# Second output-projection chunk of batch 0 prepared at the tail of the attention block instead of at the start of the projection and routing block

A Trainium2 kernel in raw Bass, reviewed for correctness before it was run.

## The reference

~~~python
import numpy as np
import jax
import jax.numpy as jnp
def _softmax(x, axis=-1):
    return jax.nn.softmax(x, axis=axis)
def _gelu(x):
    return jax.nn.gelu(x, approximate=True)
def _silu(x):
    return jax.nn.silu(x)
def _sigmoid(x):
    return jax.nn.sigmoid(x)
def _layernorm(x, axis=-1, eps=1e-05):
    m = jnp.mean(x, axis=axis, keepdims=True)
    v = jnp.var(x, axis=axis, keepdims=True)
    return (x - m) / jnp.sqrt(v + eps)
def _scatter_add(tgt, idx, src, axis=0):
    return tgt.at[idx].add(src)
def _segment_sum(src, seg, n):
    return jax.ops.segment_sum(src, seg, n)
kernel_name = 'mk_seq_preln_d1_jaxref_r4_326486'
def setup_inputs(seed: int=0):
    np.random.seed(seed)
    _w = jnp.asarray
    def _L0_attn_setup():
        import jax, jax.numpy as jnp
        import numpy as np
        H = 16
        HD = 128
        BS = 64
        SEL = 8
        WIN = 64
        BASE = 10000.0
        def _rope(t):
            n, hd = (t.shape[1], t.shape[-1])
            half = hd // 2
            inv = 1.0 / BASE ** (jnp.arange(half, dtype=jnp.float32) / half)
            th = jnp.arange(n, dtype=jnp.float32)[:, None] * inv[None, :]
            cos = jnp.cos(th)[None, :, None, :]
            sin = jnp.sin(th)[None, :, None, :]
            t1, t2 = (t[..., :half], t[..., half:])
            return jnp.concatenate([t1 * cos - t2 * sin, t1 * sin + t2 * cos], axis=-1)
        def _nsa_forward(x, Wq, Wk, Wv, Wg, Wo):
            b, n, d = x.shape
            nb = n // BS
            scale = HD ** (-0.5)
            q = (x @ Wq).reshape(b, n, H, HD)
            k = (x @ Wk).reshape(b, n, H, HD)
            v = (x @ Wv).reshape(b, n, H, HD)
            g = jax.nn.sigmoid(x @ Wg)
            g_cmp, g_slc, g_swa = jnp.split(g, 3, axis=-1)
            q = _rope(q)
            k = _rope(k)
            idx = jnp.arange(n)
            k_cmp = k.reshape(b, nb, BS, H, HD).mean(axis=2)
            v_cmp = v.reshape(b, nb, BS, H, HD).mean(axis=2)
            s_cmp = jnp.einsum('bnhd,bmhd->bhnm', q, k_cmp) * scale
            blk_end = (jnp.arange(nb) + 1) * BS - 1
            cmp_mask = idx[:, None] >= blk_end[None, :]
            p_cmp = jax.nn.softmax(jnp.where(cmp_mask[None, None], s_cmp, -1e+30), axis=-1)
            p_cmp = p_cmp * cmp_mask.any(-1)[None, None, :, None]
            o_cmp = jnp.einsum('bhnm,bmhd->bnhd', p_cmp, v_cmp)
            cur_blk = jax.nn.one_hot(idx // BS, nb, dtype=jnp.float32)
            imp = p_cmp + 2.0 * cur_blk[None, None]
            sel = jax.lax.top_k(imp, SEL)[1]
            blk_sel = jax.nn.one_hot(sel, nb).sum(-2) > 0
            causal = idx[:, None] >= idx[None, :]
            slc_mask = blk_sel[..., idx // BS] & causal[None, None]
            s_full = jnp.einsum('bnhd,bmhd->bhnm', q, k) * scale
            p_slc = jax.nn.softmax(jnp.where(slc_mask, s_full, -1e+30), axis=-1)
            o_slc = jnp.einsum('bhnm,bmhd->bnhd', p_slc, v)
            swa_mask = causal & (idx[:, None] - idx[None, :] <= WIN)
            p_swa = jax.nn.softmax(jnp.where(swa_mask[None, None], s_full, -1e+30), axis=-1)
            o_swa = jnp.einsum('bhnm,bmhd->bnhd', p_swa, v)
            o = o_cmp * g_cmp[..., None] + o_slc * g_slc[..., None] + o_swa * g_swa[..., None]
            return o.reshape(b, n, H * HD) @ Wo
        key = jax.random.key(seed)
        ks = jax.random.split(key, 6)
        B, N, D = (2, 256, 512)
        std = 0.02
        return {'x': jax.random.normal(ks[0], (B, N, D), jnp.float32), 'Wq': jax.random.normal(ks[1], (D, H * HD), jnp.float32) * std, 'Wk': jax.random.normal(ks[2], (D, H * HD), jnp.float32) * std, 'Wv': jax.random.normal(ks[3], (D, H * HD), jnp.float32) * std, 'Wg': jax.random.normal(ks[4], (D, 3 * H), jnp.float32) * std, 'Wo': jax.random.normal(ks[5], (H * HD, D), jnp.float32) * std}
    _L0_attn_in = _L0_attn_setup()
    def _L0_ffn_setup():
        import jax, jax.numpy as jnp
        import numpy as np
        B, S, D = (4, 1024, 512)
        DFF = 4 * D
        CAPACITY = 0.125
        K = int(CAPACITY * S)
        key = jax.random.key(seed)
        ks = jax.random.split(key, 8)
        sc = 1.0 / np.sqrt(D)
        return {'x': jax.random.normal(ks[0], (B, S, D), dtype=jnp.float32), 'W_r': jax.random.normal(ks[1], (D, 1), dtype=jnp.float32) * sc, 'b_r': jnp.zeros((1,), dtype=jnp.float32), 'W1': jax.random.normal(ks[2], (D, DFF), dtype=jnp.float32) * sc, 'b1': jnp.zeros((DFF,), dtype=jnp.float32), 'W2': jax.random.normal(ks[3], (DFF, D), dtype=jnp.float32) * (1.0 / np.sqrt(DFF)), 'b2': jnp.zeros((D,), dtype=jnp.float32), 'position_ids': jnp.arange(B * S, dtype=jnp.int64 if jax.config.jax_enable_x64 else jnp.int32).reshape(B, S), 'cache_position': jnp.arange(S, dtype=jnp.int64 if jax.config.jax_enable_x64 else jnp.int32)}
    _L0_ffn_in = _L0_ffn_setup()
    _d = {'L0_attn_x': _L0_attn_in['x'], 'L0_attn_Wq': _L0_attn_in['Wq'], 'L0_attn_Wk': _L0_attn_in['Wk'], 'L0_attn_Wv': _L0_attn_in['Wv'], 'L0_attn_Wg': _L0_attn_in['Wg'], 'L0_attn_Wo': _L0_attn_in['Wo'], 'L0_ffn_W_r': _L0_ffn_in['W_r'], 'L0_ffn_b_r': _L0_ffn_in['b_r'], 'L0_ffn_W1': _L0_ffn_in['W1'], 'L0_ffn_b1': _L0_ffn_in['b1'], 'L0_ffn_W2': _L0_ffn_in['W2'], 'L0_ffn_b2': _L0_ffn_in['b2'], 'L0_ffn_position_ids': _L0_ffn_in['position_ids'], 'L0_ffn_cache_position': _L0_ffn_in['cache_position']}
    _x0 = _d['L0_attn_x']
    _d['L0_attn_x'] = jax.random.normal(jax.random.fold_in(jax.random.key(seed), 1), (8, 512, 512), dtype=_x0.dtype)
    del _x0
    return _d
def reference(L0_attn_x, L0_attn_Wq, L0_attn_Wk, L0_attn_Wv, L0_attn_Wg, L0_attn_Wo, L0_ffn_W_r, L0_ffn_b_r, L0_ffn_W1, L0_ffn_b1, L0_ffn_W2, L0_ffn_b2, L0_ffn_position_ids, L0_ffn_cache_position):
    def _L0_attn_ref(x, Wq, Wk, Wv, Wg, Wo):
        import jax, jax.numpy as jnp
        import numpy as np
        H = 16
        HD = 128
        BS = 64
        SEL = 8
        WIN = 64
        BASE = 10000.0
        def _rope(t):
            n, hd = (t.shape[1], t.shape[-1])
            half = hd // 2
            inv = 1.0 / BASE ** (jnp.arange(half, dtype=jnp.float32) / half)
            th = jnp.arange(n, dtype=jnp.float32)[:, None] * inv[None, :]
            cos = jnp.cos(th)[None, :, None, :]
            sin = jnp.sin(th)[None, :, None, :]
            t1, t2 = (t[..., :half], t[..., half:])
            return jnp.concatenate([t1 * cos - t2 * sin, t1 * sin + t2 * cos], axis=-1)
        def _nsa_forward(x, Wq, Wk, Wv, Wg, Wo):
            b, n, d = x.shape
            nb = n // BS
            scale = HD ** (-0.5)
            q = (x @ Wq).reshape(b, n, H, HD)
            k = (x @ Wk).reshape(b, n, H, HD)
            v = (x @ Wv).reshape(b, n, H, HD)
            g = jax.nn.sigmoid(x @ Wg)
            g_cmp, g_slc, g_swa = jnp.split(g, 3, axis=-1)
            q = _rope(q)
            k = _rope(k)
            idx = jnp.arange(n)
            k_cmp = k.reshape(b, nb, BS, H, HD).mean(axis=2)
            v_cmp = v.reshape(b, nb, BS, H, HD).mean(axis=2)
            s_cmp = jnp.einsum('bnhd,bmhd->bhnm', q, k_cmp) * scale
            blk_end = (jnp.arange(nb) + 1) * BS - 1
            cmp_mask = idx[:, None] >= blk_end[None, :]
            p_cmp = jax.nn.softmax(jnp.where(cmp_mask[None, None], s_cmp, -1e+30), axis=-1)
            p_cmp = p_cmp * cmp_mask.any(-1)[None, None, :, None]
            o_cmp = jnp.einsum('bhnm,bmhd->bnhd', p_cmp, v_cmp)
            cur_blk = jax.nn.one_hot(idx // BS, nb, dtype=jnp.float32)
            imp = p_cmp + 2.0 * cur_blk[None, None]
            sel = jax.lax.top_k(imp, SEL)[1]
            blk_sel = jax.nn.one_hot(sel, nb).sum(-2) > 0
            causal = idx[:, None] >= idx[None, :]
            slc_mask = blk_sel[..., idx // BS] & causal[None, None]
            s_full = jnp.einsum('bnhd,bmhd->bhnm', q, k) * scale
            p_slc = jax.nn.softmax(jnp.where(slc_mask, s_full, -1e+30), axis=-1)
            o_slc = jnp.einsum('bhnm,bmhd->bnhd', p_slc, v)
            swa_mask = causal & (idx[:, None] - idx[None, :] <= WIN)
            p_swa = jax.nn.softmax(jnp.where(swa_mask[None, None], s_full, -1e+30), axis=-1)
            o_swa = jnp.einsum('bhnm,bmhd->bnhd', p_swa, v)
            o = o_cmp * g_cmp[..., None] + o_slc * g_slc[..., None] + o_swa * g_swa[..., None]
            return o.reshape(b, n, H * HD) @ Wo
        return _nsa_forward(x, Wq, Wk, Wv, Wg, Wo)
    def _L0_ffn_ref(x, W_r, b_r, W1, b1, W2, b2, position_ids, cache_position):
        import jax, jax.numpy as jnp
        import numpy as np
        B, S, D = (4, 1024, 512)
        DFF = 4 * D
        CAPACITY = 0.125
        K = int(CAPACITY * S)
        b, s, d = x.shape
        weights = jnp.einsum('bsd,do->bso', x, W_r).squeeze(-1) + b_r
        topk_vals, topk_idx = jax.lax.top_k(weights, K)
        threshold = topk_vals[:, -1]
        sel_mask = weights > threshold[:, None]
        xg = jnp.take_along_axis(x, topk_idx[..., None], axis=1)
        h = jax.nn.gelu(jnp.einsum('bkd,df->bkf', xg, W1) + b1)
        blk = jnp.einsum('bkf,fd->bkd', h, W2) + b2
        gate = (topk_vals > threshold[:, None]).astype(x.dtype)
        wg = jnp.take_along_axis(weights, topk_idx, axis=1)
        vals = blk * (wg * gate)[..., None]
        bidx = jnp.arange(b)[:, None]
        processed = jnp.zeros_like(x).at[bidx, topk_idx].add(vals)
        return processed + x * (~sel_mask)[..., None].astype(x.dtype)
    x = L0_attn_x
    x = x + _L0_attn_ref(_layernorm(x, axis=-1), L0_attn_Wq, L0_attn_Wk, L0_attn_Wv, L0_attn_Wg, L0_attn_Wo)
    x = x + _L0_ffn_ref(_layernorm(x, axis=-1), L0_ffn_W_r, L0_ffn_b_r, L0_ffn_W1, L0_ffn_b1, L0_ffn_W2, L0_ffn_b2, L0_ffn_position_ids, L0_ffn_cache_position)
    return x
_drawn_inputs = setup_inputs
def setup_inputs(seed=0):
    import zlib
    import numpy as np
    out = dict(_drawn_inputs(seed))
    spreads = {'L0_ffn_b1': (0.0, 0.288), 'L0_ffn_b2': (0.0, 0.1)}
    factors = {}
    for name, (base, spread) in spreads.items():
        noise = np.random.default_rng([zlib.crc32(name.encode()), seed]).standard_normal(out[name].shape)
        drawn = base * np.exp(spread * noise) if base else spread * noise
        out[name] = jnp.asarray(drawn.astype(out[name].dtype))
    for name, factor in factors.items():
        out[name] = (out[name] * factor).astype(out[name].dtype)
    return out
~~~

## The kernel before

This version passed the check below.

Parts that the change does not touch are left out, as marked.

~~~python
import numpy as np
import concourse.bass as bass
from concourse import mybir
from concourse.alu_op_type import AluOpType as ALU
B, N, D = 8, 512, 512
H, HD = 16, 128
BS = 64
NB = N // BS
WIN = 64
DFF = 4 * 512
KTOP = int(0.125 * 1024)
EPS = 1e-5
NEG = -1e30
P = 128
T = N // P
C = D // P
FT = DFF // P
EARLY = 4
BASE = 10000.0
F32, F32R = mybir.dt.float32, mybir.dt.float32r
ACT = mybir.ActivationFunctionType
AX = mybir.AxisListType
E1OFF = [0, 128, 384, 768]
E1W = 1280
PTOFF = [0, 512, 896, 1152]
PTQ0 = [0, 128, 256, 256]
PTW = 1408
# ... lines 28 to 50 left out
MISC = {}
# ... lines 52 to 55 left out
MISCW = _at
# ... lines 57 to 68 left out
def build(nc, x, wq, wk, wv, wg, wo, wr, br, w1, b1, w2, b2, rope_d, misc_d, late_d, out):
# ... lines 70 to 76 left out
    banks = [nc.alloc_psum_tensor(f"bank{i}", [P, 512], F32) for i in range(8)]
    o_dram = nc.dram_tensor("o_scratch", [H * B, P, N], F32, kind="Internal").ap()
# ... lines 79 to 81 left out
    normalise(nc, phase, banks, misc, m, gates, xt_hi, xt_lo, x, wg, misc_d)
    chunks = Chunks(nc, Region(nc, xt_at), banks, wo, o_dram)
    attend(nc, phase, banks, m, gates, xt_hi, xt_lo, wq, wk, wv, rope_d, o_dram, chunks)
    project_and_route(nc, xt_at, chunks, banks, m, late_d, x, wr, br, w1, b1, w2, b2, out)
def normalise(nc, phase, banks, misc, m, gates, xt_hi, xt_lo, x, wg, misc_d):
    r = Region(nc, phase)
# ... lines 88 to 101 left out
    S = nc.alloc_semaphore
# ... lines 103 to 108 left out
    NSTAT, NG = 4 + 4 + 1 + 6, T + 1
    def steps(eng, body):
        body(0, 0, True, False, False)
        body(1, 1, True, True, False)
# ... lines 113 to 117 left out
    with nc.Block() as block:
# ... lines 119 to 128 left out
        @block.gpsimd
        def _(pool):
            nc.gpsimd.memset(wg_raw[:], 0.0).then_inc(wg_zeroed, 1)
            pool.wait_ge(wg_split, 1)
            nc.gpsimd.tensor_tensor(wg_lo[:], wg_raw[:], f32(wg_hi[:]), ALU.subtract).then_inc(wg_split, 1)
        @block.vector
        def _(dve):
# ... lines 136 to 176 left out
            dve.wait_ge(misc_loaded, 16)
            steps(dve, body)
        @block.scalar
        def _(act):
            def body(i, s, stat, split, gate):
# ... lines 182 to 194 left out
                if stat:
                    act.wait_ge(stat_step, i * NSTAT + NSTAT)
                    for t in range(T):
                        nc.scalar.activation(z[:, t], xin[:, s, t], ACT.Identity, bias=minus[:, t:t + 1],
                                             scale=y[:, t:t + 1]).then_inc(z_ready, 1)
            steps(act, body)
        @block.tensor
        def _(pe):
# ... lines 203 to 224 left out
            pe.wait_ge(wg_split, 2)
            steps(pe, body)
def attend(nc, phase, banks, m, gates, xt_hi, xt_lo, wq, wk, wv, rope_d, o_dram, chunks):
    r = Region(nc, phase)
# ... lines 229 to 257 left out
    S = nc.alloc_semaphore
# ... lines 259 to 277 left out
    NC = T + 3 + 4
    w_dram = [w.rearrange("(c p) n -> p c n", p=P) for w in (wq, wk, wv)]
    QB = [4, 5, 5]
    def steps(eng, body, start=lambda h: None, projections_done=lambda: None, spare=lambda: None):
        start(0)
        body(0, 0, True, False, False, False)
# ... lines 284 to 286 left out
        with eng.Fori(1, H) as h:
            body(h * B - 1, B - 1, True, True, True, h)
            start(h)
            with eng.Fori(0, B - 1) as b:
                body(h * B + b, b, True, True, True, False)
        body(H * B - 1, B - 1, True, True, True, False)
        projections_done()
        body(H * B, None, False, True, True, False)
        spare()
        body(H * B + 1, None, False, False, True, False)
    with nc.Block() as block:
        @block.sync
        def _(sp):
            def load_weights(h):
                for k in range(3):
                    if not isinstance(h, int):
                        sp.wait_ge(w_split[k], h * 2)
                    sp.dma_start(w_raw[k][:], w_dram[k][:, :, bass.ds(h * HD, HD)]).then_inc(w_loaded[k], 16)
            def swap(u, k):
                sp.wait_ge(evacuated[k], u + 1)
                sp.dma_start(s_swap[k][0:64, :], s_full[k][64:128, :]).then_inc(swapped[k], 16)
                sp.dma_start(s_swap[k][64:128, :], s_full[k][0:64, :]).then_inc(swapped[k], 16)
            def body(u, b, project, score, end, split):
                if split is not False:
                    load_weights(split)
                if project:
                    swap(u, 0)
                    swap(u, 1)
                if end:
                    sp.wait_ge(out_evacuated, u)
                    sp.dma_start(o_dram[bass.ds(u - 2, 1)].rearrange("o p n -> p (o n)"), o_sb[:]).then_inc(out_slot_free, 16)
            load_weights(0)
            sp.dma_start(rope[:].rearrange("p a n -> p (a n)"), rope_d).then_inc(rope_loaded, 16)
            def load_chunks():
                sp.wait_ge(projected[2], H * B)
                chunks.load_first(sp, 0)
            steps(sp, body, projections_done=load_chunks)
            sp.wait_ge(out_slot_free, 16 + 16 * H * B)
        @block.gpsimd
        def _(pool):
            def turn_cos(u, k):
                pool.wait_ge(evacuated[k], u + 1)
                nc.gpsimd.tensor_tensor(cosed[k][:], s_full[k][:], rope[:, 0, :], ALU.mult).then_inc(cos_done[k], 1)
            def turn_sin(u, k):
                pool.wait_ge(swapped[k], u * 32 + 32)
                nc.gpsimd.tensor_tensor(s_swap[k][:], s_swap[k][:], rope[:, 1, :], ALU.mult).then_inc(sin_done[k], 1)
                pool.wait_ge(cos_done[k], u + 1)
                pool.wait_ge(sin_done[k], u + 1)
                nc.gpsimd.tensor_tensor(s_full[k][:], cosed[k][:], s_swap[k][:], ALU.add).then_inc(roped[k], 1)
            def low(u, k):
                pool.wait_ge(hi_done[k], u + 1)
                nc.gpsimd.tensor_tensor(qk_lo[k][:], s_full[k][:], f32(qk_hi[k][:]), ALU.subtract).then_inc(lo_done[k], 1)
            def body(u, b, project, score, end, split):
                if project:
                    for part in (turn_cos, turn_sin, low):
                        for k in range(2):
                            part(u, k)
            nc.gpsimd.memset(o_sb[:], 0.0).then_inc(out_slot_free, 16)
            nc.gpsimd.memset(neg1[:], 0.0).then_inc(out_evacuated, 1)
            pool.wait_ge(rope_loaded, 16)
            steps(pool, body, spare=lambda: chunks.low(pool, 0, 0, 1))
        @block.tensor
        def _(pe):
            head = [0]
            def project_one(u, b, k, h2):
                n = 0
                for c in range(C):
                    for w, v in ((w_hi, xt_hi), (w_hi, xt_lo), (w_lo, xt_hi)):
                        last = nc.tensor.matmul(banks[QB[k]][:, :], w[k][:, c, :], v[:, bass.ds(b, 1), c, :],
                                                start=(n == 0), stop=(n == 3 * C - 1))
                        n += 1
                last.then_inc(projected[k], 1)
            def body(u, b, project, score, end, split):
                first = isinstance(u, int) and u < 1
                if project:
                    pe.wait_ge(w_split[0], head[0] * 2 + 2)
                    project_one(u, b, 0, None)
                    pe.wait_ge(w_split[1], head[0] * 2 + 2)
                    if not first:
                        pe.wait_ge(evacuated[2], u)
                    project_one(u, b, 1, None)
                if score:
                    pe.wait_ge(lo_done[0], u)
                    pe.wait_ge(lo_done[1], u)
                    for t in range(T):
                        w = max(256, (t + 1) * P)
                        if end:
                            pe.wait_ge(window_masked, (u - 2) * T + t + 1)
                        for n, (x, v) in enumerate(((qk_hi[0], qk_hi[1]), (qk_hi[0], qk_lo[1]), (qk_lo[0], qk_hi[1]))):
                            last = nc.tensor.matmul(banks[t][:, 0:w], x[:, t * P:(t + 1) * P], v[:, 0:w], start=(n == 0), stop=(n == 2))
                        last.then_inc(scores_ready, 1)
                if end:
                    pe.wait_ge(out_evacuated, u - 1)
                    pe.wait_ge(v_lo_done, u - 1)
                    if project:
                        pe.wait_ge(evacuated[0], u + 1)
                    pe.wait_ge(probs_ready, (u - 2) * T + T)
                    for bank, js in ((6, (0,)), (7, (1,)), (4, (2, 3))):
# ... lines 385 to 416 left out
            def first_chunk():
                pe.wait_ge(window_masked, H * B * T)
                chunks.multiply(pe, 0, 0, first=True)
            pe.wait_ge(zeros_set, 2)
            steps(pe, body, start, spare=first_chunk)
        @block.scalar
        def _(act):
# ... lines 424 to 449 left out
                        else:
                            nc.scalar.activation(pt_hi[:, PTOFF[2]:PTOFF[2] + 256], banks[4][:, 0:256], ACT.Copy)
                            nc.scalar.activation(pt_hi[:, PTW - P:PTW], banks[4][:, 256:384], ACT.Copy).then_inc(pt_hi_done, 1)
                if score:
                    for t in range(T):
                        w = (t + 1) * P
                        act.wait_ge(negmax, u)
                        nc.scalar.activation(e1[:, E1OFF[t]:E1OFF[t] + w], banks[t][:, 0:w], ACT.Exp, bias=neg1[:, t:t + 1],
                                             accum_out=sums[:, 1, t:t + 1]).then_inc(exp_full, 1)
                if project:
                    high(u, 0)
                    high(u, 1)
                    if score:
                        act.wait_ge(v_transposed, u)
                    evacuate(u, 2)
                if score:
                    act.wait_ge(negmax2, u)
                    for t in range(T):
                        lo = WIN if t == 0 else 0
                        nc.scalar.activation(e2[:, t, lo:], e2[:, t, lo:], ACT.Exp, bias=neg2[:, t:t + 1],
                                             accum_out=sums[:, 2, t:t + 1]).then_inc(exp_win, 1)
                        if t == 0:
                            act.wait_ge(cmp_step, (u - 1) * NC + T + 3)
                            nc.scalar.activation(sc[:], sc2[:], ACT.Exp).then_inc(exp_cmp, 1)
                if end:
                    act.wait_ge(out_ready, u - 1)
                    act.wait_ge(out_slot_free, (u - 2) * 16 + 16)
                    nc.scalar.activation(o_sb[:], banks[6][:, :], ACT.Copy).then_inc(out_evacuated, 1)
                if score:
                    act.wait_ge(v_transposed, u)
                    nc.scalar.activation(v_hi[:].rearrange("p t d -> p (t d)"), banks[7][:, :], ACT.Copy).then_inc(v_hi_done, 1)
                if split is not False:
                    split_weights(split, 2)
            for k in range(3):
                split_weights(0, k)
            steps(act, body, spare=lambda: chunks.high_first(act, 0))
        @block.vector
        def _(dve):
            def split_weights(h, k):
                dve.wait_ge(w_split[k], h * 2 + 1)
                nc.vector.tensor_tensor(w_lo[k][:], w_raw[k][:], f32(w_hi[k][:]), ALU.subtract).then_inc(w_split[k], 1)
            def mix(t):
                nb = 2 * (t + 1)
                e = e1[:, E1OFF[t]:E1OFF[t] + nb * BS].rearrange("p (n s) -> p n s", s=BS)
                nc.vector.scalar_tensor_tensor(out=e, in0=e, scalar=coef[:, 1, t:t + 1],
                                               in1=cb[:, t, 0:nb].rearrange("p (n o) -> p n o", o=1).to_broadcast([P, nb, BS]),
                                               op0=ALU.mult, op1=ALU.add).then_inc(mixed, 1)
            def mix_window(v, t):
                lo = WIN if t == 0 else 0
                dve.wait_ge(mixed, v * T + t + 1)
                e = e1[:, E1OFF[t] + t * P - WIN + lo:E1OFF[t] + (t + 1) * P]
                nc.vector.scalar_tensor_tensor(out=e, in0=e2[:, t, lo:], scalar=coef[:, 2, t:t + 1], in1=e,
                                               op0=ALU.mult, op1=ALU.add).then_inc(probs_ready, 1)
            def body(u, b, project, score, end, split):
                v = u - 1
                if score:
                    for t in range(T):
                        diagonal = banks[t][:, t * P:(t + 1) * P]
                        dve.wait_ge(scores_ready, v * T + t + 1)
                        if t:
                            nc.vector.reduce_max(neg_before[:, t:t + 1], banks[t][:, 0:t * P], AX.X, negate=True).then_inc(masked, 1)
                        else:
                            nc.vector.memset(neg_before[:, 0:1], 3e38).then_inc(masked, 1)
                        nc.vector.tensor_tensor_reduce(out=diagonal, in0=diagonal, in1=m("causal"), scale=1.0, scalar=-3e38,
                                                       op0=ALU.add, op1=ALU.max, accum_out=max1[:, t:t + 1]).then_inc(masked, 1)
                    dve.wait_ge(masked, v * 2 * T + 2 * T)
                    nc.vector.scalar_tensor_tensor(out=neg1[:], in0=max1[:], scalar=-1.0, in1=neg_before[:],
                                                   op0=ALU.mult, op1=ALU.min).then_inc(negmax, 1)
                if end:
                    for g in range(3):
                        w = (512, 384, 384)[g]
                        dve.wait_ge(pt_hi_done, (u - 2) * 3 + g + 1)
                        if g < 2:
# ... lines 523 to 555 left out
                    dve.wait_ge(exp_cmp, v + 1)
                    nc.vector.reduce_sum(sums[:, 0, :], sc[:], AX.X).then_inc(cmp_step, 1)
                    dve.wait_ge(cmp_step, v * NC + T + 4)
                    nc.vector.reciprocal(coef[:, 0:2], sums[:, 0:2]).then_inc(cmp_step, 1)
                    dve.wait_ge(cmp_step, v * NC + T + 5)
                    nc.vector.tensor_tensor(coef[:, 0:2], coef[:, 0:2], gates[:, bass.ds(v, 1), 0:2].rearrange("p o r t -> p (o r) t"),
                                            ALU.mult).then_inc(cmp_step, 1)
                    dve.wait_ge(cmp_step, v * NC + T + 6)
                    nc.vector.tensor_tensor(cb[:], sc[:], coef[:, 0, :].rearrange("p (t o) -> p t o", o=1).to_broadcast([P, T, NB]),
                                            ALU.mult).then_inc(cmp_step, 1)
                    dve.wait_ge(cmp_step, v * NC + T + 7)
                    for t in range(T):
                        mix(t)
                        if t == 1:
                            dve.wait_ge(exp_win, v * T + T)
                            nc.vector.reciprocal(coef[:, 2], sums[:, 2]).then_inc(win_step, 1)
                        if t == 1:
                            dve.wait_ge(v_hi_done, v + 1)
                            nc.vector.tensor_tensor(v_lo[:].rearrange("p t d -> p (t d)"), banks[7][:, :],
                                                            f32(v_hi[:].rearrange("p t d -> p (t d)")), ALU.subtract).then_inc(v_lo_done, 1)
                        if t == 2:
                            dve.wait_ge(win_step, v * 2 + 1)
                            nc.vector.tensor_tensor(coef[:, 2], coef[:, 2], gates[:, bass.ds(v, 1), 2].rearrange("p o t -> p (o t)"),
                                                    ALU.mult).then_inc(win_step, 1)
                    dve.wait_ge(win_step, v * 2 + 2)
                    for t in range(T):
                        mix_window(v, t)
                if split is not False:
                    split_weights(split, 2)
            nc.vector.memset(f32(pt_hi[:, PTOFF[3]:PTOFF[3] + P]), 0.0).then_inc(zeros_set, 1)
            nc.vector.memset(f32(pt_lo[:, PTOFF[3]:PTOFF[3] + P]), 0.0).then_inc(zeros_set, 1)
            nc.vector.memset(sc[:], 0.0).then_inc(zeros_set, 1)
            dve.wait_ge(zeros_set, 3)
            for k in range(3):
                split_weights(0, k)
            steps(dve, body, spare=lambda: chunks.low_wo(dve, 0))
class Chunks:
    def __init__(self, nc, r, banks, wo, o_dram):
        self.nc, self.banks = nc, banks
        self.G = 4
        self.K = H // self.G
        self.wo_hi, self.wo_lo = r("wo_hi", [P, H, D], F32R), r("wo_lo", [P, H, D], F32R)
        self.o_raw = [r(f"o_raw{s}", [P, self.G, N]) for s in range(2)]
        self.o_hi, self.o_lo = [None, None], [None, None]
        for s in range(2):
            self.o_hi[s], self.o_lo[s] = r(f"o_hi{s}", [P, self.G, N], F32R), r(f"o_lo{s}", [P, self.G, N], F32R)
        self.end = r.at
        self.o_v = o_dram.rearrange("(h b) p n -> p h b n", b=B)
        self.wo_v = wo.rearrange("(k g p) d -> k p g d", p=P, g=self.G)
        S = nc.alloc_semaphore
        self.raw_loaded = [S("raw_loaded0"), S("raw_loaded1")]
        self.hi_split, self.lo_split, self.chunk_used = S("hi_split"), S("lo_split"), S("chunk_used")
        self.acc_ready, self.x1_ready = S("acc_ready"), S("x1_ready")
        self.wo_hi_split, self.wo_lo_split = S("wo_hi_split"), S("wo_lo_split")
    def load_first(self, sp, k):
        if k:
            sp.wait_ge(self.wo_lo_split, k)
        sp.dma_start(self.o_raw[0][:], self.wo_v[k]).then_inc(self.raw_loaded[0], 16)
        if k:
            sp.wait_ge(self.lo_split, k)
        sp.dma_start(self.o_raw[1][:], self.o_v[:, k * self.G:(k + 1) * self.G, 0, :]).then_inc(self.raw_loaded[1], 16)
    def high_first(self, act, k):
        act.wait_ge(self.raw_loaded[0], k * 16 + 16)
        self.nc.scalar.activation(self.wo_hi[:, k * self.G:(k + 1) * self.G, :], self.o_raw[0][:], ACT.Copy).then_inc(self.wo_hi_split, 1)
        act.wait_ge(self.raw_loaded[1], k * 16 + 16)
        if k >= 2:
            act.wait_ge(self.chunk_used, k + 1)
        self.nc.scalar.activation(self.o_hi[k % 2][:], self.o_raw[1][:], ACT.Copy).then_inc(self.hi_split, 1)
    def low_wo(self, dve, k):
        dve.wait_ge(self.wo_hi_split, k + 1)
        self.nc.vector.tensor_tensor(self.wo_lo[:, k * self.G:(k + 1) * self.G, :], self.o_raw[0][:],
                                     f32(self.wo_hi[:, k * self.G:(k + 1) * self.G, :]), ALU.subtract).then_inc(self.wo_lo_split, 1)
    def low(self, pool, b, k, slot):
        pool.wait_ge(self.hi_split, b * self.K + k + 1)
        self.nc.gpsimd.tensor_tensor(self.o_lo[k % 2][:], self.o_raw[slot][:], f32(self.o_hi[k % 2][:]),
                                     ALU.subtract).then_inc(self.lo_split, 1)
# ... lines 632 to 648 left out
def project_and_route(nc, at, chunks, banks, m, late_d, x, wr, br, w1, b1, w2, b2, out):
    r = Region(nc, chunks.end)
    zsel_hi = r("zsel_hi", [P, C, B * P], F32R)
    zsel_lo = r("zsel_lo", [P, C, B * P], F32R)
    place = r("place", [P, B, N], F32R)
    weight = r("weight", [P, B, T])
    base_dram = nc.dram_tensor("base_scratch", [B, P, T, D], F32, kind="Internal").ap()
    G, K, wo_hi, wo_lo = chunks.G, chunks.K, chunks.wo_hi, chunks.wo_lo
    o_raw, o_hi, o_lo, o_v = chunks.o_raw, chunks.o_hi, chunks.o_lo, chunks.o_v
    raw_loaded, hi_split, lo_split, chunk_used = chunks.raw_loaded, chunks.hi_split, chunks.lo_split, chunks.chunk_used
    wo_lo_split = chunks.wo_lo_split
    xin = r("xin2", [P, T, D])
    x1 = r("x1", [P, T, D])
# ... lines 662 to 673 left out
    S = nc.alloc_semaphore
    small_loaded = S("small_loaded")
    x_loaded, acc_ready, x1_ready = S("x2_loaded"), chunks.acc_ready, chunks.x1_ready
    step, sd_ready, z2_ready = S("route_step"), S("sd2_ready"), S("z2_ready")
    diag_ready, row_ready, sel_ready, slot_ready = S("diag_ready"), S("row_ready"), S("sel_ready"), S("slot_ready")
    onehot_ready, zsel_ready, place_ready = S("onehot_ready"), S("zsel_ready"), S("place_ready")
    zsel_hi_done, zsel_lo_done, place_done = S("zsel_hi_done"), S("zsel_lo_done"), S("place_done")
    base_ready, base_stored = S("base_ready"), S("base_stored")
    NS = 4 + 4 + 1 + 5 + T + 1 + 1 + T + 1 + 3 + 1
    def batches(eng, body):
        with eng.Fori(0, B - 1) as b:
            body(b, True)
        body(B - 1, False)
    def wait_used(eng):
        eng.wait_ge(chunk_used, B * K + 2)
    ex_sync, ex_gpsimd, ex_scalar, ex_tensor, ex_vector = experts(
        nc, at, banks, zsel_hi, zsel_lo, place, weight, base_dram, (wait_used, zsel_lo_done, place_done, base_stored),
        w1, b1, w2, b2, out)
    with nc.Block() as block:
        @block.sync
        def _(sp):
            def load_o(b, k):
                sp.wait_ge(lo_split, b * K + k - 1)
                sp.dma_start(o_raw[k % 2][:], o_v[:, k * G:(k + 1) * G, bass.ds(b, 1), :].rearrange("p g o n -> p (g o) n"))\
                    .then_inc(raw_loaded[k % 2], 16)
            def load_x(b):
                sp.wait_ge(x1_ready, b * T + 1)
                sp.dma_start(xin[:], x[bass.ds(b, 1)].rearrange("o (t p) d -> p (o t) d", p=P)).then_inc(x_loaded, 16)
            def body(b, more):
                if more:
                    for k in range(K):
                        load_o(b + 1, k)
                        if k == 1:
                            load_x(b + 1)
                else:
                    for f in range(EARLY):
                        first(f)
                sp.wait_ge(base_ready, b * T + T)
                sp.dma_start(base_dram[bass.ds(b, 1)].rearrange("o p t d -> p (o t) d"), x1[:]).then_inc(base_stored, 16)
            for k in range(1, K):
                chunks.load_first(sp, k)
                if k == 1:
                    sp.dma_start(wr_all[:], wr.rearrange("d o -> o d").to_broadcast([P, D])).then_inc(small_loaded, 16)
                    sp.dma_start(late[:], late_d).then_inc(small_loaded, 16)
                    sp.dma_start(br_all[:], br.rearrange("(o d) -> o d", o=1).to_broadcast([P, 1])).then_inc(small_loaded, 16)
            sp.wait_ge(wo_lo_split, K)
            load_x(0)
            first, rest = ex_sync(sp)
            batches(sp, body)
            rest()
        @block.scalar
        def _(act):
            def high(b, k):
                act.wait_ge(raw_loaded[k % 2], b * 32 + (k // 2) * 16 + 48)
                act.wait_ge(chunk_used, b * K + k + 1)
                nc.scalar.activation(o_hi[k % 2][:], o_raw[k % 2][:], ACT.Copy).then_inc(hi_split, 1)
            def body(b, more):
                if more:
                    high(b + 1, 0)
                    high(b + 1, 1)
                else:
                    first(-1)
                act.wait_ge(step, b * NS + 9)
                nc.scalar.activation(sd[:], ve[:], ACT.Sqrt).then_inc(sd_ready, 1)
                if more:
                    high(b + 1, 2)
                    high(b + 1, 3)
                else:
                    for f in range(EARLY):
                        first(f)
                act.wait_ge(zsel_ready, b + 1)
                nc.scalar.activation(zsel_hi[:, :, bass.ds(b * P, P)], banks[6][:, :].rearrange("p (c s) -> p c s", c=C),
                                     ACT.Copy).then_inc(zsel_hi_done, 1)
                act.wait_ge(place_ready, b + 1)
                nc.scalar.activation(place[:, bass.ds(b, 1), :], banks[7][:, :], ACT.Copy).then_inc(place_done, 1)
            for k in range(1, K):
                chunks.high_first(act, k)
            first, rest = ex_scalar(act)
            batches(act, body)
            rest()
        @block.gpsimd
        def _(pool):
            nc.gpsimd.memset(y[:], 0.0).then_inc(chunk_used, 1)
            nc.gpsimd.memset(yy[:], 0.0).then_inc(chunk_used, 1)
            nc.gpsimd.memset(sd[:], 0.0).then_inc(x1_ready, 1)
            nc.gpsimd.memset(ve[:], 0.0).then_inc(base_stored, 16)
            for k in range(1, K):
                chunks.low(pool, 0, k, 1)
            with pool.Fori(0, B - 1) as b:
                for k in range(K):
                    chunks.low(pool, b + 1, k, k % 2)
            first, rest = ex_gpsimd(pool)
            for f in range(EARLY):
                first(f)
            rest()
        @block.tensor
        def _(pe):
            def body(b, more):
                if more:
                    chunks.multiply(pe, b + 1, 0)
                else:
                    pe.wait_ge(x1_ready, B * T + 1)
                    first(0)
                pe.wait_ge(diag_ready, b * T + T)
                nc.tensor.matmul(banks[4 if more else 6][:, :], ones, diag[:], start=True, stop=True).then_inc(row_ready, 1)
                if more:
                    chunks.multiply(pe, b + 1, 1)
                else:
                    first(1)
                pe.wait_ge(sel_ready, b + 1)
                nc.tensor.matmul(banks[5 if more else 6][:, 0:T], before, sel[:], start=True, stop=False)
                nc.tensor.matmul(banks[5 if more else 6][:, 0:T], ones, selcum[:], start=False, stop=True).then_inc(slot_ready, 1)
                if more:
                    chunks.multiply(pe, b + 1, 2)
                else:
                    first(2)
                pe.wait_ge(onehot_ready, b * T + T)
                for c in range(C):
                    for t in range(T):
                        last = nc.tensor.matmul(banks[6][:, c * P:(c + 1) * P], z2[:, t, c * P:(c + 1) * P], onehot[:, t, :],
                                                start=(t == 0), stop=(t == T - 1))
                last.then_inc(zsel_ready, 1)
                for t in range(T):
                    last = nc.tensor.transpose(banks[7][:, t * P:(t + 1) * P], onehot[:, t, :], m("ident"))
                last.then_inc(place_ready, 1)
                if more:
                    chunks.multiply(pe, b + 1, 3)
                else:
                    first(3)
            for k in range(1, K):
                chunks.multiply(pe, 0, k, first=True)
            first, rest = ex_tensor(pe)
            batches(pe, body)
            rest()
        @block.vector
        def _(dve):
# ... lines 810 to 860 left out
                    v.tensor_scalar(diag[:, t * P:(t + 1) * P], m("ident"), wcol[:, t:t + 1], None, ALU.mult).then_inc(diag_ready, 1)
                if not more:
                    first(1)
                dve.wait_ge(row_ready, b + 1)
                for t in range(T):
                    after()
                    did(v.tensor_scalar(junk[:], banks[4 if more else 6][:, :], wcol[:, t:t + 1], None, ALU.is_ge, ALU.add,
                                        accum_out=count[:, t:t + 1]))
                after()
                did(v.tensor_scalar(sel[:], count[:], float(KTOP), None, ALU.is_lt))
                after()
                did(v.tensor_copy(selcum[:, 1:2], sel[:, 0:1]))
                v.tensor_scalar(unsel[:], sel[:], -1.0, 1.0, ALU.mult, ALU.add).then_inc(step, 1)
                at[0] += 1
                after()
                did(v.tensor_tensor(selcum[:, 2:3], selcum[:, 1:2], sel[:, 1:2], ALU.add))
                after()
                v.tensor_tensor(selcum[:, 3:4], selcum[:, 2:3], sel[:, 2:3], ALU.add).then_inc(sel_ready, 1)
                if not more:
                    first(2)
                for t in range(T):
                    v.scalar_tensor_tensor(out=x1[:, t], in0=z2[:, t], scalar=unsel[:, t:t + 1], in1=x1[:, t],
                                           op0=ALU.mult, op1=ALU.add).then_inc(base_ready, 1)
                dve.wait_ge(slot_ready, b + 1)
                did(v.tensor_copy(slot_sb[:], banks[5 if more else 6][:, 0:T]))
                after()
                for t in range(T):
                    v.tensor_scalar(onehot[:, t], slots, slot_sb[:, t:t + 1], sel[:, t:t + 1],
                                    ALU.is_equal, ALU.mult).then_inc(onehot_ready, 1)
                if not more:
                    first(3)
                dve.wait_ge(zsel_hi_done, b + 1)
                v.tensor_tensor(zsel_lo[:, :, bass.ds(b * P, P)], banks[6][:, :].rearrange("p (c s) -> p c s", c=C),
                                f32(zsel_hi[:, :, bass.ds(b * P, P)]), ALU.subtract).then_inc(zsel_lo_done, 1)
                assert at[0] == NS, (at[0], NS)
            v.memset(selcum[:], 0.0)
            for k in range(1, K):
                chunks.low_wo(dve, k)
            first, rest = ex_vector(dve)
            batches(dve, body)
            rest()
def experts(nc, at, banks, zsel_hi, zsel_lo, place, weight, base_dram, routed, w1, b1, w2, b2, out):
    wait_used, zsel_lo_done, place_done, base_stored = routed
    r = Region(nc, at)
    GB = 4
    NG = B // GB
    w1_raw, w2_raw = ([r(f"{n}{s}", [P, 512]) for s in range(2)] for n in ("w1_raw", "w2_raw"))
    w1_hi, w1_lo, w2_hi, w2_lo = ([r(f"{n}{s}", [P, 512], F32R) for s in range(2)] for n in ("w1_hi", "w1_lo", "w2_hi", "w2_lo"))
    b1_sb = r("b1_sb", [P, FT])
    b2_all = r("b2_all", [P, D])
    hid = [r(f"hid{s}", [P, GB * P]) for s in range(2)]
    hid_hi = [r(f"hid_hi{s}", [P, GB * P], F32R) for s in range(2)]
    hid_lo = [r(f"hid_lo{s}", [P, GB * P], F32R) for s in range(2)]
    ff = r("ff", [P, GB, D])
    ff_hi, ff_lo = r("ff_hi", [P, GB, D], F32R), r("ff_lo", [P, GB, D], F32R)
    NBASE = 4
    base = [r(f"base{s}", [P, T, D]) for s in range(NBASE)]
    assert r.at <= nc.sbuf_usable_end, r.at
    w1_v = w1.rearrange("(c p) f -> p c f", p=P)
    w2_v = w2.rearrange("(f p) d -> f p d", p=P)
    S = nc.alloc_semaphore
    bias_loaded = S("bias_loaded")
    w_loaded = [S("w12_loaded0"), S("w12_loaded1")]
    w1_hi_done, w1_lo_done, w2_hi_done, w2_lo_done = S("w1_hi_done"), S("w1_lo_done"), S("w2_hi_done"), S("w2_lo_done")
    hid_ready, gelu_done, hid_hi_done, hid_lo_done = S("hid_ready"), S("gelu_done"), S("hid_hi_done"), S("hid_lo_done")
    step_done, ffacc_ready, ff_ready = S("step_done"), S("ffacc_ready"), S("ff_ready")
    ff_hi_done, ff_lo_done = S("ff_hi_done"), S("ff_lo_done")
    spread_ready, final_ready = S("spread_ready"), S("final_ready")
    base_loaded = [S(f"base_loaded{s}") for s in range(NBASE)]
    stored = [S(f"stored{s}") for s in range(NBASE)]
    def spread_bank(n):
        return 6 + n % 2 if n < GB * T else 4 + n % T
    def early(f, body):
# ... lines 934 to 944 left out
    def sync(sp):
# ... lines 946 to 999 left out
        return first, rest
    def gpsimd(pool):
        def low(pair, s, f, first, last):
            for raw, hi, lo, hi_done, lo_done in ((w1_raw, w1_hi, w1_lo, w1_hi_done, w1_lo_done),
                                                  (w2_raw, w2_hi, w2_lo, w2_hi_done, w2_lo_done)):
                pool.wait_ge(hi_done, pair * 2 + s + 1)
                nc.gpsimd.tensor_tensor(lo[s][:], raw[s][:], f32(hi[s][:]), ALU.subtract).then_inc(lo_done, 1)
        def rest():
            for g in range(NG):
                tiles(pool, g, low)
        return lambda f: early(f, low), rest
    def scalar(act):
        def high(which, pair, s):
# ... lines 1013 to 1048 left out
    def tensor(pe):
# ... lines 1050 to 1088 left out
        def first(f):
            if f == 0:
                pe.wait_ge(zsel_lo_done, GB)
                hidden(0, 0, 0)
            early(f, lambda *at: step(0, *at))
        def rest():
            tiles(pe, 0, lambda *at: step(0, *at))
            tiles(pe, 1, lambda *at: step(1, *at))
            for b in range(GB, B):
                for t in range(T):
                    spread(b, t)
        return first, rest
    def vector(dve):
        def low(pair, s, f, first, last):
            dve.wait_ge(hid_hi_done, pair * 2 + s + 1)
            nc.vector.tensor_tensor(hid_lo[s][:], hid[s][:], f32(hid_hi[s][:]), ALU.subtract).then_inc(hid_lo_done, 1)
# ... lines 1105 to 1121 left out
        def low_and_final(pair, s, f, first, last):
            low(pair, s, f, first, last)
            if first:
                for q in range(GB):
# ... lines 1126 to 1128 left out
        def rest():
            dve.wait_ge(bias_loaded, 32)
            tiles(dve, 0, low)
            rows(0)
            tiles(dve, 1, low_and_final)
            rows(1)
            low_rows(1, 0)
            for q in range(GB):
                if q + 1 < GB:
                    low_rows(1, q + 1)
                for t in range(T):
                    final(GB + q, t)
        return lambda f: early(f, low), rest
    return sync, gpsimd, scalar, tensor, vector
_INS = ["L0_attn_x", "L0_attn_Wq", "L0_attn_Wk", "L0_attn_Wv", "L0_attn_Wg", "L0_attn_Wo", "L0_ffn_W_r", "L0_ffn_b_r",
# ... lines 1144 to 1149 left out
def kernel(**inputs):
# ... lines 1151 to 1154 left out
    for name, a in given(inputs).items():
        arrays[f"in_{name}"] = a
        args.append(nc.dram_tensor(f"in_{name}", a.shape, mybir.dt.from_np(a.dtype), kind="ExternalInput").ap())
    out = nc.dram_tensor("out", (B, N, D), F32, kind="ExternalOutput").ap()
# ... lines 1159 to 1162 left out
~~~

## The change

The output projection of batch 0 works through four chunks of `Wo` and of the attention output, and chunk 0 is already loaded, split and multiplied while attention drains. This change also brings chunk 1's loads and its high/low splits forward into that tail. The DMA runs in the `spare` slot, and the ScalarE, VectorE and GpSimd splits run after the last attention step. The projection block then starts its preparation loops at chunk 2, so TensorE finds chunk 1 ready when the block opens.

~~~diff
--- before.py
+++ after.py
@@ -319,9 +319,9 @@
             sp.dma_start(rope[:].rearrange("p a n -> p (a n)"), rope_d).then_inc(rope_loaded, 16)
             def load_chunks():
                 sp.wait_ge(projected[2], H * B)
                 chunks.load_first(sp, 0)
-            steps(sp, body, projections_done=load_chunks)
+            steps(sp, body, projections_done=load_chunks, spare=lambda: chunks.load_first(sp, 1))
             sp.wait_ge(out_slot_free, 16 + 16 * H * B)
         @block.gpsimd
         def _(pool):
             def turn_cos(u, k):
@@ -344,8 +344,9 @@
             nc.gpsimd.memset(o_sb[:], 0.0).then_inc(out_slot_free, 16)
             nc.gpsimd.memset(neg1[:], 0.0).then_inc(out_evacuated, 1)
             pool.wait_ge(rope_loaded, 16)
             steps(pool, body, spare=lambda: chunks.low(pool, 0, 0, 1))
+            chunks.low(pool, 0, 1, 1)
         @block.tensor
         def _(pe):
             head = [0]
             def project_one(u, b, k, h2):
@@ -482,8 +483,9 @@
                     split_weights(split, 2)
             for k in range(3):
                 split_weights(0, k)
             steps(act, body, spare=lambda: chunks.high_first(act, 0))
+            chunks.high_first(act, 1)
         @block.vector
         def _(dve):
             def split_weights(h, k):
                 dve.wait_ge(w_split[k], h * 2 + 1)
@@ -588,8 +590,9 @@
             dve.wait_ge(zeros_set, 3)
             for k in range(3):
                 split_weights(0, k)
             steps(dve, body, spare=lambda: chunks.low_wo(dve, 0))
+            chunks.low_wo(dve, 1)
 class Chunks:
     def __init__(self, nc, r, banks, wo, o_dram):
         self.nc, self.banks = nc, banks
         self.G = 4
@@ -709,11 +712,11 @@
                     for f in range(EARLY):
                         first(f)
                 sp.wait_ge(base_ready, b * T + T)
                 sp.dma_start(base_dram[bass.ds(b, 1)].rearrange("o p t d -> p (o t) d"), x1[:]).then_inc(base_stored, 16)
-            for k in range(1, K):
+            for k in range(2, K):
                 chunks.load_first(sp, k)
-                if k == 1:
+                if k == 2:
                     sp.dma_start(wr_all[:], wr.rearrange("d o -> o d").to_broadcast([P, D])).then_inc(small_loaded, 16)
                     sp.dma_start(late[:], late_d).then_inc(small_loaded, 16)
                     sp.dma_start(br_all[:], br.rearrange("(o d) -> o d", o=1).to_broadcast([P, 1])).then_inc(small_loaded, 16)
             sp.wait_ge(wo_lo_split, K)
@@ -745,9 +748,9 @@
                 nc.scalar.activation(zsel_hi[:, :, bass.ds(b * P, P)], banks[6][:, :].rearrange("p (c s) -> p c s", c=C),
                                      ACT.Copy).then_inc(zsel_hi_done, 1)
                 act.wait_ge(place_ready, b + 1)
                 nc.scalar.activation(place[:, bass.ds(b, 1), :], banks[7][:, :], ACT.Copy).then_inc(place_done, 1)
-            for k in range(1, K):
+            for k in range(2, K):
                 chunks.high_first(act, k)
             first, rest = ex_scalar(act)
             batches(act, body)
             rest()
@@ -756,9 +759,9 @@
             nc.gpsimd.memset(y[:], 0.0).then_inc(chunk_used, 1)
             nc.gpsimd.memset(yy[:], 0.0).then_inc(chunk_used, 1)
             nc.gpsimd.memset(sd[:], 0.0).then_inc(x1_ready, 1)
             nc.gpsimd.memset(ve[:], 0.0).then_inc(base_stored, 16)
-            for k in range(1, K):
+            for k in range(2, K):
                 chunks.low(pool, 0, k, 1)
             with pool.Fori(0, B - 1) as b:
                 for k in range(K):
                     chunks.low(pool, b + 1, k, k % 2)
@@ -893,9 +896,9 @@
                 v.tensor_tensor(zsel_lo[:, :, bass.ds(b * P, P)], banks[6][:, :].rearrange("p (c s) -> p c s", c=C),
                                 f32(zsel_hi[:, :, bass.ds(b * P, P)]), ALU.subtract).then_inc(zsel_lo_done, 1)
                 assert at[0] == NS, (at[0], NS)
             v.memset(selcum[:], 0.0)
-            for k in range(1, K):
+            for k in range(2, K):
                 chunks.low_wo(dve, k)
             first, rest = ex_vector(dve)
             batches(dve, body)
             rest()
~~~

## The check

The check is the build for the chip, then a run in the instruction-level simulator with its race detector on. The run must end, and the outputs must be finite and agree with the reference within bounds. The ways it can end:

A. it passes
B. a data race: two accesses to the same memory (SBUF, PSUM or DRAM) that nothing orders, a PSUM bank conflict among them
C. a semaphore race: a wait that different increments can meet, or an increment or clear that is not ordered with a wait and can change what the wait sees
D. deadlock or hang: instructions wait on each other for ever, whether the build finds the cycle, the simulator stops, or the run times out
E. NaN or inf turns up in an output or on the way
F. wrong values: finite, but they differ from the reference by more than the check allows
G. a read of memory that was never written or still holds another tile's data, or an access out of bounds
H. the build refuses the kernel: no space, an operand or instruction that the hardware rules do not allow, or a check of the builder such as low-precision accumulation
I. the chip stops the program with an error

## The review, before the run

**Space.** `Chunks` starts at `xt_at`. It takes 32+32 KiB (`wo_hi`, `wo_lo`), 16 KiB (`o_raw`) and 32 KiB (`o_hi`, `o_lo`), 112 KiB in all. `xt_hi` and `xt_lo` hold 8·4·512·4 B = 64 KiB each. The newly used `o_hi[1]`, `o_lo[1]`, `wo_hi[:, 4:8]` and `wo_lo[:, 4:8]` therefore stay inside dead `xt` space. They are written only after `sp.wait_ge(projected[2], H * B)`, through `raw_loaded`. Safe.

**Reuse of `o_raw`.** `load_first(sp, 1)` waits for `wo_lo_split` ≥ 1 before refilling `o_raw[0]`. That covers VectorE's read, and ScalarE's read through `wo_hi_split`. It waits for `lo_split` ≥ 1 before refilling `o_raw[1]`, which covers GpSimd and, through `hi_split`, ScalarE. Safe.

**DRAM.** Chunk 1 reads heads 4..7 of batch 0, units 32, 40, 48 and 56. ScalarE's `out_slot_free` waits feed `out_evacuated`, which sync has waited on up to H·B. Those stores landed long before. Safe.

**Deadlock.** Sync's `spare` waits need only chunk 0's splits, which need loads issued in `projections_done`. ScalarE's `body(H*B)` needs `out_slot_free` up to the store of unit H·B−3, issued earlier. The final `body(H*B+1)` needs the store of H·B−2, issued before `spare`. ScalarE, VectorE and GpSimd handle chunk 1 after their last body. No cycle.

**Counts.** After the attention block `raw_loaded` is 32 and 32, and `hi_split`, `lo_split`, `wo_hi_split` and `wo_lo_split` are each 2. Chunk 2 then waits for 48, 48, 3 and 3. By batch 1 `raw_loaded[0]` has reached 64, and `high(1, 0)` waits for 80. The `k == 2` move keeps the three `small_loaded` transfers. Consistent.

**PSUM and numerics.** The accumulating banks and the arithmetic do not change. Chunk 1's matmuls stay in the second block.

**`chunk_used`, the least trusted place.** Three kinds of increment meet here: TensorE's use of each chunk, and the two priming ones in the second block, `nc.gpsimd.memset(y[:], 0.0).then_inc(chunk_used, 1)` and the same for `yy`. ScalarE's chunk 2 does `act.wait_ge(self.chunk_used, k + 1)`, that is ≥ 3. This is meant to be chunk 0 plus both memsets.

Before the change, GpSimd ran `y`, `yy` and then `low(pool, 0, 1, 1)` in one in-order stream. TensorE's chunk 1 needed that `lo_split`, so its increment always came after both memsets. The order was chunk 0, `y`, `yy`, chunk 1, and the third increment was always `yy`.

Now `low(pool, 0, 1, 1)` sits in the attention block and `lo_split` is already 2 when the second block opens. In the visible code nothing holds `chunks.multiply(pe, 0, 1, first=True)` behind the memsets. The order is chunk 0, then `y`, `yy` and chunk 1 with TensorE unordered against GpSimd. The wait for 3 can be met by chunk 0 + `y` + `yy`, or by chunk 0 + `y` + chunk 1.

The data seems safe either way. TensorE is in order, so any three increments include chunk 0, the last reader of `o_hi[0]`. The wait for 4 at chunk 3 needs all four, because chunk 2's multiply depends on GpSimd's later `low`. The memsets of `y` and `yy` still precede VectorE's use through `low(pool, 0, 2, 1)`. A detector that looks only at memory would pass it. One that requires each wait to be met by a fixed set of increments would refuse it.

In the code shown, every other semaphore fed by two engines has its increments chained: `w_split`, `out_evacuated`, `out_slot_free`, `x1_ready`. The body of `multiply` is not shown. A wait there on something GpSimd does in the second block would restore the order, but chunk 0 runs in the first block by the same path.

Chances: A 36, B 5, C 49, D 3, E 1, F 2, G 2, H 1, I 1.

Forecast: C.

## The result

The version failed with a semaphore race.

~~~text
SemaphoreRace: PE (I-3934) increments semaphore 120:chunk_used from 3 to 4 and is not ordered after Activation (I-3378)'s wait for it >= 3, which can be met by Pool (I-3739) (incremented it to 2), Pool (I-3740) (incremented it to 3) and also by Pool (I-3739) (incremented it to 2) and this update: on hardware the wait may pass after either.
~~~

## The repair

A later version passed the same check. Against the failing version:

~~~diff
--- before.py
+++ after.py
@@ -337,18 +337,20 @@
                 pool.wait_ge(hi_done[k], u + 1)
                 nc.gpsimd.tensor_tensor(qk_lo[k][:], s_full[k][:], f32(qk_hi[k][:]), ALU.subtract).then_inc(lo_done[k], 1)
             def body(u, b, project, score, end, split):
                 if project:
                     for part in (turn_cos, turn_sin, low):
                         for k in range(2):
                             part(u, k)
             nc.gpsimd.memset(o_sb[:], 0.0).then_inc(out_slot_free, 16)
             nc.gpsimd.memset(neg1[:], 0.0).then_inc(out_evacuated, 1)
+            nc.gpsimd.memset(sums[:], 0.0).then_inc(chunks.chunk_used, 1)
+            nc.gpsimd.memset(coef[:], 0.0).then_inc(chunks.chunk_used, 1)
             pool.wait_ge(rope_loaded, 16)
             steps(pool, body, spare=lambda: chunks.low(pool, 0, 0, 1))
             chunks.low(pool, 0, 1, 1)
         @block.tensor
         def _(pe):
             head = [0]
             def project_one(u, b, k, h2):
                 n = 0
                 for c in range(C):
@@ -750,20 +752,18 @@
                 act.wait_ge(place_ready, b + 1)
                 nc.scalar.activation(place[:, bass.ds(b, 1), :], banks[7][:, :], ACT.Copy).then_inc(place_done, 1)
             for k in range(2, K):
                 chunks.high_first(act, k)
             first, rest = ex_scalar(act)
             batches(act, body)
             rest()
         @block.gpsimd
         def _(pool):
-            nc.gpsimd.memset(y[:], 0.0).then_inc(chunk_used, 1)
-            nc.gpsimd.memset(yy[:], 0.0).then_inc(chunk_used, 1)
             nc.gpsimd.memset(sd[:], 0.0).then_inc(x1_ready, 1)
             nc.gpsimd.memset(ve[:], 0.0).then_inc(base_stored, 16)
             for k in range(2, K):
                 chunks.low(pool, 0, k, 1)
             with pool.Fori(0, B - 1) as b:
                 for k in range(K):
                     chunks.low(pool, b + 1, k, k % 2)
             first, rest = ex_gpsimd(pool)
             for f in range(EARLY):
~~~

## Which parts matter

Each of these was run through the same check:

- only the part of the repair at lines 346 to 346 (from `pool.wait_ge(rope_loaded, 16)`) of the failing version: failed with a data race ("RaceCondition: Single-core race (core 0) / WRITE(o_hi1_865) without proper synchronization with prior op READ(o_hi1_865) which is PE instruction #9778, but this WRITE is only synchronized with PE instructions through #9776. / Prior Instruction I-3890 :  PE Matmult out=[dt.float32@bank0_set:[[512, 128], [1, 512]]] in=[dt.float32r@wo_lo_860_set+2048:[[8192, 128], [1, 512]], dt.float32r@o_hi1_865_set:[[2048, 128], [1, 128]]] start_tensor_calc=False stop_tensor_calc=False tile_size=(128, 128) tile_position=(0, 0) ")
- only the part of the repair at lines 759 to 760 (from `nc.gpsimd.memset(y[:], 0.0).then_inc(chunk_used, 1)`) of the failing version: deadlocked ("DeadlockException: Deadlock detected! / simulate(): machine quiescent with 10 timeline(s) still parked — deadlock: /   core 0 I-3073: parked on SemWait { wait: SyncWait { sync_type: semaphore, id: 119, ant_name: Some("lo_split"), wait_mode: sem_ge_imm, wait_value: Some(3), wait_reg: None }, receive_overhead_ns: 0 }")

## Why

`chunk_used` is incremented by two engines. TensorE increments it as it finishes with a chunk. GpSimd adds two priming increments at the top of the second block: `nc.gpsimd.memset(y[:], 0.0).then_inc(chunk_used, 1)` and the same for `yy`.

ScalarE waits on it in `high_first`: `act.wait_ge(self.chunk_used, k + 1)` under `if k >= 2`. A threshold of 3 comes only from k = 2, because `high(b + 1, k)` starts at 5. That wait is meant to stand for chunk 0 plus the two memsets.

**Before the change.** GpSimd ran `y`, `yy`, then `low(pool, 0, 1, 1)` in one stream. TensorE's chunk 1 needed the `lo_split` from that `low`. The deadlock text of the second part run agrees that `lo_split` gates later work. The third increment was therefore always `yy`.

**After it.** `chunks.low(pool, 0, 1, 1)` runs at the end of the attention block, and the second block's GpSimd loop starts at `range(2, K)`. TensorE still runs chunk 1 in the second block, `for k in range(1, K): chunks.multiply(pe, 0, k, first=True)`, and nothing holds it behind the memsets.

The tool's arithmetic follows. Chunk 0 leaves the value at 1. The only two GpSimd increments of `chunk_used` in the failing version are `y` and `yy`, so they are I-3739 (to 2) and I-3740 (to 3). I-3934 on TensorE, from 3 to 4, fits chunk 1's increment. The wait for 3 can be met by `y` and `yy`, or by `y` and chunk 1. That is the reported ambiguity.

**The repair.** It has two halves, and both are needed. It deletes the `y` and `yy` memsets with their increments, and adds two primings in the attention block before `steps(pool, body, ...)`, carried by memsets of `sums` and `coef`. GpSimd runs these before `low(pool, 0, 0, 1)`, which chunk 0's multiply needs. The order becomes priming, priming, chunk 0, chunk 1. Value 3 now means chunk 0 is finished and 4 means chunk 1 is finished. The total stays at B*K + 2, which `wait_used` expects.

This removes the ambiguity at its source. What the memsets clear is not part of the cure: `sums` and `coef` only serve as carriers.

**Addition alone.** This gives four primings, two more than the thresholds count on. Chunk 3 writes `o_hi[1]` after a wait for 4, which chunk 0 with three primings can meet. The message shows that fault. Its read uses `wo_lo` at offset 2048. With rows of 16·512 = 8192 elements that is head 4, the first of chunk 1, and the write to `o_hi1` is not ordered after it.

**Deletion alone.** In code order, ScalarE's `high_first(act, 2)` waits for 3 and then does the split that raises `hi_split`. GpSimd's `low(pool, 0, 2, 1)` comes after that split and raises `lo_split`. TensorE's chunk 2 would give the third `chunk_used` increment only after that. Without primings, chunks 0 and 1 give only 2. ScalarE therefore waits for TensorE's chunk 2, whose input waits through GpSimd for ScalarE. The printed wait for `lo_split` ≥ 3 fits sync's `load_first(sp, 3)` and also TensorE; the text does not say which engine is parked.

The body of `multiply` is left out, so the exact instruction that carries its increment is not shown. Why the first part run reported a data race and not a semaphore race is not settled.

## On a chip

By the code, probably only the checker objects. Any three of chunk 0, `y`, `yy` and chunk 1 include chunk 0 (chunk 1 follows it on TensorE, and the Trainium skill's "TensorE: Matmul & The Clock Gate" says matmuls complete in program order), so `o_hi[0]` is free whichever way the wait is met. This rests on the increment sitting on the chunk's last matmul, which is in omitted lines, and no chip run is shown.

## The review in hindsight

The review forecast C and named the right semaphore. The step that decided it was following what used to order the increments: "TensorE's chunk 1 needed that `lo_split`, so its increment always came after both memsets." It then noticed that the moved `low` removed that order. It listed the two ways to meet the wait for 3, and the tool printed the same two.

It also separated memory safety from wait identity. It showed that any three increments include chunk 0, so a data race was not the first report to expect.

One small flaw: "every other semaphore fed by two engines has its increments chained" lists four names and omits `base_stored`. That semaphore gets 16 from the `ve` memset on GpSimd and 16 from each of sync's stores to `base_dram`. The passing repair leaves it unchanged, so nothing came of the omission.

## What to carry to other kernels

When work moves earlier across a block boundary, list every semaphore whose increments were ordered only through that work, including priming increments that share an engine's stream with it. For each wait, write down every set of increments that can reach the threshold; more than one set is refused here even where the data is safe. Move primings together with the work that ordered them, keep their total, and list the sets again for each wait: adding them without deleting the old ones gave a data race here, and deleting without adding gave a deadlock.
